# A change to a kernel

A Trainium2 kernel in Tile for eight cores. Each change is traced through the code before it is run; then its result is given, and at the end why.

## The inputs

From the reference program:

~~~python
kernel_name = 'mk_prb_d1_jaxref_r4_78d7f6'
_drawn_inputs = setup_float32
def setup_float32(seed: int=0):
    np.random.seed(seed)
    _w = jnp.asarray
    def _L0_attn_setup():
        import jax, jax.numpy as jnp
        import numpy as np
        D_MODEL = 256
        D_STATE = 16
        D_CONV = 4
        EXPAND = 2
        D_INNER = D_MODEL * EXPAND
        B_SZ = 2
        SEQ = 1024
        key = jax.random.key(0)
        ks = jax.random.split(key, 11)
        rn = lambda i, shape, scale=1.0: jax.random.normal(ks[i], shape, jnp.float32) * scale
        return {'x': rn(0, (B_SZ, SEQ, D_MODEL)), 'W_in': rn(1, (D_MODEL, D_INNER), D_MODEL ** (-0.5)), 'b_in': rn(2, (D_INNER,), 0.01), 'conv_w': rn(3, (D_INNER, 1, D_CONV), 0.1), 'conv_b': rn(4, (D_INNER,), 0.01), 'A': rn(5, (D_STATE, D_STATE), 0.1), 'Bp': rn(6, (D_STATE,)), 'Cp': rn(7, (D_STATE,)), 'Dp': rn(8, (1,)), 'W_out': rn(9, (D_INNER, D_MODEL), D_INNER ** (-0.5)), 'b_out': rn(10, (D_MODEL,), 0.01)}
    _L0_attn_in = _L0_attn_setup()
    def _L0_ffn_setup():
        import jax, jax.numpy as jnp
        import numpy as np
        NUM_HEADS = 16
        TOP_K = 2
        key = jax.random.key(0)
        ks = jax.random.split(key, 5)
        B, S, D, E = (4, 512, 256, 8)
        scale = 0.02
        return {'x': jax.random.normal(ks[0], (B, S, D), dtype=jnp.float32), 'W_qkv': jax.random.normal(ks[1], (D, 3 * D), dtype=jnp.float32) * scale, 'b_qkv': jnp.zeros((3 * D,), dtype=jnp.float32), 'W_gate': jax.random.normal(ks[2], (D, E), dtype=jnp.float32) * scale, 'b_gate': jnp.zeros((E,), dtype=jnp.float32), 'W_experts': jax.random.normal(ks[3], (E, D, D), dtype=jnp.float32) * scale, 'b_experts': jnp.zeros((E, D), dtype=jnp.float32)}
    _L0_ffn_in = _L0_ffn_setup()
    _d = {'L0_attn_x': _L0_attn_in['x'], 'L0_attn_W_in': _L0_attn_in['W_in'], 'L0_attn_b_in': _L0_attn_in['b_in'], 'L0_attn_conv_w': _L0_attn_in['conv_w'], 'L0_attn_conv_b': _L0_attn_in['conv_b'], 'L0_attn_A': _L0_attn_in['A'], 'L0_attn_Bp': _L0_attn_in['Bp'], 'L0_attn_Cp': _L0_attn_in['Cp'], 'L0_attn_Dp': _L0_attn_in['Dp'], 'L0_attn_W_out': _L0_attn_in['W_out'], 'L0_attn_b_out': _L0_attn_in['b_out'], 'L0_ffn_W_qkv': _L0_ffn_in['W_qkv'], 'L0_ffn_b_qkv': _L0_ffn_in['b_qkv'], 'L0_ffn_W_gate': _L0_ffn_in['W_gate'], 'L0_ffn_b_gate': _L0_ffn_in['b_gate'], 'L0_ffn_W_experts': _L0_ffn_in['W_experts'], 'L0_ffn_b_experts': _L0_ffn_in['b_experts']}
    _x0 = _d['L0_attn_x']
    _d['L0_attn_x'] = jax.random.normal(jax.random.fold_in(jax.random.key(0), 1), (8, 512, 256), dtype=_x0.dtype)
    del _x0
    return _d
def setup_float32(seed=0):
    import zlib
    import numpy as np
    out = dict(_drawn_inputs(seed))
    spreads = {'L0_ffn_b_qkv': (0.0, 0.1),
     'L0_ffn_b_gate': (0.0, 0.273),
     'L0_ffn_b_experts': (0.0, 0.361)}
    factors = {'L0_attn_b_in': 8.0, 'L0_attn_b_out': 6.082, 'L0_ffn_W_qkv': 4.433}
    for name, (base, spread) in spreads.items():
        noise = np.random.default_rng([zlib.crc32(name.encode()), seed]).standard_normal(out[name].shape)
        drawn = base * np.exp(spread * noise) if base else spread * noise
        out[name] = jnp.asarray(drawn.astype(out[name].dtype))
    for name, factor in factors.items():
        out[name] = (out[name] * factor).astype(out[name].dtype)
    return out
def setup_inputs():
    return {k: jnp.asarray(v).astype(jnp.bfloat16) for k, v in setup_float32(0).items()}
~~~

## The kernel

This version passes the check below. Lines that stand in the diff are not repeated here, as marked.

~~~python
import concourse.bass as bass
import concourse.tile as tile
from concourse import mybir
from concourse.libnrt import PhysicalAddress, get_dma_mask_from_physical, logical_to_physical_core_id
BF = mybir.dt.bfloat16
F32 = mybir.dt.float32
ALU = mybir.AluOpType
AF = mybir.ActivationFunctionType
AX = mybir.AxisListType
ENG = mybir.EngineType
ALL = ("core_a", "core_b", "hbm")
def input_shard_spec():
    return {"L0_attn_x": (ALL, None, None)}
def kernel(tc: tile.TileContext, ins: dict, outs: list) -> None:
    nc = tc.nc
# ... lines 16 to 26 stand in the diff
    ts = bass.ts
    with tc.collective(replica_groups=[list(range(8))], shared_outs=[e[:] for e in every], sems=4) as cc:
        for arm in tc.SwitchCoreId([ENG.Pool, ENG.SP], n=128):
            rank = arm.logical % 8
            base = arm.logical - rank
            dst = PhysicalAddress.from_phys(logical_to_physical_core_id(base))
            if rank == 0:
                cc.wait_entry_barrier(synchronizes=[e[:] for e in every])
                total = 0
                for r in range(1, 8):
                    m = get_dma_mask_from_physical(logical_to_physical_core_id(base + r), dst.phys)
                    total += bin(m).count("1")
                for s in range(4):
                    nc.sync.dma_start(out=out[0, ts(s, 128), :], in_=o_sb[s][:])
                    cc.wait_inc(cc.sems[s], total, acquire=[every[s][:]])
                    nc.sync.dma_start(out=out[1:8, ts(s, 128), :].rearrange("r p d -> p r d"), in_=every[s][:])
            else:
                mask = get_dma_mask_from_physical(int(arm) % 128, dst.phys)
# ... lines 45 to 50 stand in the diff
    kp = nc.dram_tensor("kp_scratch", [1, 640], BF)
    cd = nc.dram_tensor("c_scratch", [32, 128], BF)
    x = ins["L0_attn_x"]
    x_sb = cp.tile([128, 4, 256], BF, name="x_sb")
    xv = x[0, :, :].rearrange("(s p) d -> p s d", p=128)
    nc.sync.dma_start(out=x_sb[:, 0:2, :], in_=xv[:, 0:2, :])
    nc.scalar.dma_start(out=x_sb[:, 2:4, :], in_=xv[:, 2:4, :])
    a_bf = cp.tile([16, 32], BF, name="a_bf")
    A = ins["L0_attn_A"]
    nc.scalar.dma_start(out=a_bf[:, 0:16], in_=A[:, :])
    nc.scalar.dma_start(out=a_bf[:, 16:32], in_=A[:, :].rearrange("i j -> j i"))
    wqkv = cp.tile([128, 2, 768], BF, name="wqkv")
    wv = ins["L0_ffn_W_qkv"][:, :].rearrange("(c p) n -> p c n", p=128)
    nc.sync.dma_start(out=wqkv[:, :, 0:512], in_=wv[:, :, 0:512])
    bq_bf = cp.tile([128, 6], BF, name="bq_bf")
    nc.sync.dma_start(out=bq_bf[:], in_=ins["L0_ffn_b_qkv"][:].rearrange("(c p) -> p c", p=128))
    bc_bf = cp.tile([16, 2], BF, name="bc_bf")
    nc.sync.dma_start(out=bc_bf[:, 0:1], in_=ins["L0_attn_Bp"][:].unsqueeze(1))
    nc.sync.dma_start(out=bc_bf[:, 1:2], in_=ins["L0_attn_Cp"][:].unsqueeze(1))
    nc.sync.dma_start(out=wqkv[:, :, 512:768], in_=wv[:, :, 512:768])
    wones = cp.tile([128, 512], BF, name="wones")
    V.memset(wones[:], 1.0)
    ones = wones[:, 0:128]
    dum = cp.tile([128, 1], F32, name="dum")
    V.memset(dum[:], 0.0)
    zk = cp.tile([1, 128], BF, name="zk")
    V.memset(zk[:], 0.0)
    eps = cp.tile([128, 1], F32, name="eps")
    V.memset(eps[:], 1e-5)
    S.activation(out=dum[:], in_=dum[:], func=AF.Sqrt)
    ident = cp.tile([128, 128], BF, name="ident")
    P.affine_select(out=ident[:], in_=ones, pattern=[[-1, 128]], base=0, channel_multiplier=1,
                    compare_op=ALU.is_equal, fill=0.0)
    wg = cp.tile([128, 2, 8], BF, name="wg")
    P.dma_start(out=wg[:], in_=ins["L0_ffn_W_gate"][:, :].rearrange("(c p) n -> p c n", p=128))
    bg = cp.tile([128, 8], BF, name="bg")
    P.dma_start(out=bg[:], in_=ins["L0_ffn_b_gate"][:].unsqueeze(0).broadcast_to([128, 8]))
    ones_f = cp.tile([128, 4, 2], F32, name="ones_f")
    P.memset(ones_f[:], 1.0)
    blk = cp.tile([128, 4, 2], F32, name="blk")
    P.affine_select(out=blk[:], in_=ones_f[:], pattern=[[-32, 4], [-16, 2]], base=0, channel_multiplier=1,
                    compare_op=ALU.is_ge, fill=0.0)
    P.affine_select(out=blk[:], in_=blk[:], pattern=[[32, 4], [16, 2]], base=15, channel_multiplier=-1,
                    compare_op=ALU.is_ge, fill=0.0)
    vext = cp.tile([128, 4, 16, 17], BF, name="vext")
    P.memset(vext[:, :, :, 16:17], 1.0)
    S0 = cp.tile([16, 32], F32, name="S0")
    X = cp.tile([16, 16], F32, name="Xall")
    Y = cp.tile([16, 32], F32, name="Yall")
    P.tensor_copy(out=X[:, 0:1], in_=bc_bf[:, 0:1])
    P.tensor_copy(out=Y[:, 0:1], in_=bc_bf[:, 1:2])
    nc.sync.dma_start(out=kp[0:1, 0:128], in_=zk[:])
    d_bf = cp.tile([1, 1], BF, name="d_bf")
    nc.sync.dma_start(out=d_bf[:], in_=ins["L0_attn_Dp"][:].unsqueeze(1))
    cw_bf = cp.tile([128, 4, 4], BF, name="cw_bf")
    nc.sync.dma_start(out=cw_bf[:], in_=ins["L0_attn_conv_w"][:, 0, :].rearrange("(c p) j -> p c j", p=128))
    cb_bf = cp.tile([128, 4, 2], BF, name="cb_bf")
    nc.sync.dma_start(out=cb_bf[:, :, 0], in_=ins["L0_attn_conv_b"][:].rearrange("(c p) -> p c", p=128))
    nc.sync.dma_start(out=cb_bf[:, :, 1], in_=ins["L0_attn_b_in"][:].rearrange("(c p) -> p c", p=128))
    win = cp.tile([128, 2, 512], BF, name="win")
    nc.sync.dma_start(out=win[:], in_=ins["L0_attn_W_in"][:, :].rearrange("(c p) n -> p c n", p=128))
    wex = cp.tile([128, 8, 2, 256], BF, name="wex")
    for e2 in range(2):
# ... lines 114 to 144 stand in the diff
    rstd = cp.tile([128, 4], F32, name="rstd")
    xn = cp.tile([128, 4, 256], BF, name="xn")
    xnT = cp.tile([128, 2, 512], BF, name="xnT")
    for h in range(2):
        for s in (2 * h, 2 * h + 1):
            V.bn_stats(out=st6[:, s, :], in_=x_sb[:, s, :])
        for s in (2 * h, 2 * h + 1):
            V.bn_aggr(out=mv[:, s, :], in_=st6[:, s, :])
        S.activation(out=rstd[:, ts(h, 2)], in_=mv[:, ts(h, 2), 1], func=AF.Sqrt, bias=eps[:])
    S.activation(out=dum[:], in_=dum[:], func=AF.Exp)
    S.activation(out=S0[:], in_=a_bf[:], func=AF.Tanh)
    for h in range(2):
        V.reciprocal(out=rstd[:, ts(h, 2)], in_=rstd[:, ts(h, 2)])
        for s in (2 * h, 2 * h + 1):
            V.tensor_scalar(out=xn[:, s, :], in0=x_sb[:, s, :], scalar1=mv[:, s, 0:1], scalar2=rstd[:, s:s + 1],
                            op0=ALU.subtract, op1=ALU.mult)
    for h in range(2):
        tp = scp.tile([128, 2, 2, 128], BF, name="tp", tag="sc")
        for si in range(2):
            for c in range(2):
                T.transpose(out=tp[:, c, si, :], in_=xn[:, h * 2 + si, ts(c, 128)], identity=ident[:])
        dummy(2 - h)
        V.tensor_copy(out=xnT[:, :, ts(h, 256)], in_=tp[:].rearrange("p c s t -> p c (s t)"))
    mk = cp.tile([128, 2], F32, name="mk")
    bq = cp.tile([128, 6], F32, name="bq")
    V.tensor_reduce(out=mk[:], in_=blk[:].rearrange("p g e -> p e g"), axis=AX.X, op=ALU.add)
    V.tensor_copy(out=bq[:], in_=bq_bf[:])
# ... lines 172 to 220 stand in the diff
    gm = cp.tile([128, 4, 8], F32, name="gm")
    gi = cp.tile([128, 4, 8], mybir.dt.uint32, name="gi")
    gf = cp.tile([128, 4, 2], F32, name="gf")
    ge = cp.tile([128, 4, 8], F32, name="ge")
    sel = cp.tile([128, 4, 2, 8], F32, name="sel")
    gs = cp.tile([128, 4], F32, name="gs")
    cmb = cp.tile([128, 8, 4], BF, name="cmb")
    io_i = cp.tile([128, 8], mybir.dt.int32, name="io_i")
# ... lines 229 to 266 stand in the diff
    P.memset(upad[:, :, 0:8], 0.0)
    P.memset(brow[:], 0.0)
    P.memset(cT[:], 0.0)
    P.memset(cT[0:32, :], 1.0)
    jrev = cp.tile([128, 128], BF, name="jrev")
    P.affine_select(out=jrev[:], in_=ones, pattern=[[1, 128]], base=-127, channel_multiplier=1,
                    compare_op=ALU.is_equal, fill=0.0)
    nc.sync.dma_start(out=brow[0:8, :], in_=ins["L0_ffn_b_experts"][:, :])
    nc.sync.dma_start(out=brow[8:9, :], in_=ins["L0_attn_b_out"][:].unsqueeze(0))
    nc.sync.dma_start(out=brow[9:10, :], in_=ins["L0_ffn_b_qkv"][512:768].unsqueeze(0))
    cw = cp.tile([128, 4, 4], F32, name="cw")
# ... lines 278 to 424 stand in the diff
~~~

## The check

Each version is built for the chip and then run in the instruction-level simulator with its race detector on. The run must end, and the outputs must be finite and agree with the reference within bounds. A version can fail by a data race, a semaphore race, a deadlock, NaN or inf, wrong values, a read of memory that it has not written, or a refusal by the build. The simulator fills memory that was never written with NaN and refuses most reads of bytes that still belong to an earlier tile. Tile gives a tile its slot at its first write; tiles of one tag take their slots in the order in which the code first writes them, while other ready work may be reordered; a deadlock over slots is found when the kernel is built.

## Change 1, to the kernel above

~~~diff
--- before.py
+++ after.py
@@ -16,11 +16,11 @@
     with (
         tc.sbuf_pool(name="const", bufs=1) as cp,
         tc.sbuf_pool(name="work", bufs=2) as wp,
-        tc.sbuf_pool(name="pt", bufs=14) as ptp,
+        tc.sbuf_pool(name="pt", bufs=64) as ptp,
         tc.psum_pool(name="sc", bufs=5) as scp,
         tc.psum_pool(name="mm", bufs=1) as mmp,
     ):
-        if True:
+        with tc.manual_schedule(engines={ENG.PE, ENG.Activation, ENG.DVE, ENG.Pool, ENG.SP}):
             o_sb, every = _body(tc, nc, ins, cp, wp, ptp, scp, mmp)
             _gather(tc, nc, outs[0], o_sb, every)
 def _gather(tc, nc, out, o_sb, every):
@@ -45,6 +45,50 @@
                 for s in range(4):
                     cc.remote_dma(every[s][:, rank - 1, :], o_sb[s][:], remote_sem=cc.sems[s],
                                   pid=dst.pnc, routing_id=dst.rid, dma_engine_mask=mask)
+POOL_CONV = (0,)
+class _Stage:
+    def __init__(self, name, engs, fn, deps, alloc, free, prio, bonus, lag):
+        self.name, self.engs, self.fn, self.deps = name, engs, fn, deps
+        self.alloc, self.free, self.prio, self.bonus, self.lag = alloc, free, prio, bonus, lag
+    def run(self):
+        self.fn(self.eng, self.bank)
+def _order(stages, clock, banks):
+    clock, banks = dict(clock), dict(banks)
+    lat = 0.12
+    done, order, todo = {}, [], list(stages)
+    holder = {h: b for b, h in banks.items() if isinstance(h, str)}
+    while todo:
+        best = None
+        for t in todo:
+            if any(d not in done for d in t.deps):
+                continue
+            bank, ready = None, 0.0
+            if t.alloc:
+                free = [(at, b) for b, at in banks.items() if not isinstance(at, str)]
+                if not free:
+                    continue
+                ready, bank = min(free)
+            for eng, cost in t.engs.items():
+                at = max([clock[eng], ready] + [done[d][0] + (lat if done[d][1] != eng else 0.06) for d in t.deps])
+                key = (at - t.bonus + (cost if len(t.engs) > 1 else 0.0) * 0.5, t.prio)
+                if at <= clock[eng] + t.bonus:
+                    key = (clock[eng], t.prio)
+                if best is None or key < best[0]:
+                    best = (key, t, eng, cost, at, bank)
+        _, t, eng, cost, at, bank = best
+        t.eng, t.bank = eng, bank
+        end = at + cost
+        clock[eng] = end
+        done[t.name] = (end + t.lag, eng)
+        if t.alloc:
+            holder[t.alloc] = bank
+            banks[bank] = t.alloc
+        if t.free:
+            banks[holder.pop(t.free)] = end + lat
+        t.at = at
+        order.append(t)
+        todo.remove(t)
+    return order
 def _body(tc, nc, ins, cp, wp, ptp, scp, mmp):
     ts = bass.ts
     V, P, S, T = nc.vector, nc.gpsimd, nc.scalar, nc.tensor
@@ -114,31 +158,12 @@
         nc.sync.dma_start(out=wex[:, ts(e2, 4), :, :],
                           in_=ins["L0_ffn_W_experts"][ts(e2, 4), :, :].rearrange("e (c p) n -> p e c n", p=128))
     wout = cp.tile([128, 4, 256], BF, name="wout")
-    def general(shape, dt=F32, tag="gen"):
-        return mmp.tile(shape, dt, name=tag, tag=tag)
-    warm = general([128, 512], tag="acc")
+    def general(shape, dt=F32, bank=0):
+        return mmp.tile(shape, dt, name=f"b{bank}", tag=f"b{bank}")
+    warm = general([128, 512], bank=2)
     def dummy(n):
         for _ in range(n):
             T.matmul(warm[:, 0:256], lhsT=ones, rhs=wones[:, 0:256], start=True, stop=True)
-    st = {"S": S0}
-    def chain(step, tag="acc"):
-        small = general([16, 64], tag=tag)
-        sc_ = st["S"]
-        PW, PT = sc_[:, 0:16], sc_[:, 16:32]
-        if step < 8:
-            T.matmul(small[:, 0:16], lhsT=PT, rhs=PW, start=True, stop=True)
-            T.matmul(small[:, 16:32], lhsT=PW, rhs=PT, start=True, stop=True)
-        n = 2 ** step if step < 4 else 2 ** (step - 4)
-        if step < 4:
-            T.matmul(small[:, 32:32 + n], lhsT=PT, rhs=X[:, 0:n], start=True, stop=True)
-        else:
-            T.matmul(small[:, 32:32 + n], lhsT=PW, rhs=Y[:, 0:n], start=True, stop=True)
-        if step < 8:
-            s2 = cp.tile([16, 32], F32, name=f"S{step + 1}")
-            V.tensor_copy(out=s2[:], in_=small[:, 0:32])
-            st["S"] = s2
-        dst = X if step < 4 else Y
-        V.tensor_copy(out=dst[:, n:2 * n], in_=small[:, 32:32 + n])
     dummy(18)
     st6 = cp.tile([128, 4, 6], F32, name="st6")
     mv = cp.tile([128, 4, 2], F32, name="mv")
@@ -172,49 +197,82 @@
     qT = [cp.tile([128, 512], BF, name=f"qT{m}") for m in range(2)]
     kT = [[cp.tile([128, 512], BF, name=f"kT{m}{e}") for e in range(2)] for m in range(2)]
     qk_ps = {}
-    def qk_mm(m):
-        ps = qk_ps[m] = (general([128, 512], tag="gen"), general([128, 512], tag="moe"))
+    def qk_mm(m, w, bank):
+        ps = qk_ps[m, w] = general([128, 512], bank=bank)
         for h in range(2):
-            for w in (1, 0):
-                for c in range(2):
-                    T.matmul(ps[w][:, ts(h, 256)], lhsT=wqkv[:, c, w * 256 + m * 128:w * 256 + (m + 1) * 128],
-                             rhs=xnT[:, c, ts(h, 256)], start=(c == 0), stop=(c == 1))
+            for c in range(2):
+                T.matmul(ps[:, ts(h, 256)], lhsT=wqkv[:, c, w * 256 + m * 128:w * 256 + (m + 1) * 128],
+                         rhs=xnT[:, c, ts(h, 256)], start=(c == 0), stop=(c == 1))
+    def bias_evac(eng, out, ps, bias):
+        if eng == "ACT":
+            S.activation(out=out, in_=ps, func=AF.Identity, bias=bias)
+        else:
+            V.tensor_scalar(out=out, in0=ps, scalar1=bias, scalar2=None, op0=ALU.add)
+    def q_evac(m, eng):
+        bias_evac(eng, qT[m][:], qk_ps[m, 0][:], bq[:, m:m + 1])
     def k_evac(m, e):
-        V.tensor_scalar(out=kT[m][e][:], in0=qk_ps[m][1][:], scalar1=bq[:, 2 + m:3 + m],
+        V.tensor_scalar(out=kT[m][e][:], in0=qk_ps[m, 1][:], scalar1=bq[:, 2 + m:3 + m],
                         scalar2=mk[:, e:e + 1], op0=ALU.add, op1=ALU.mult)
+    st = {"S": S0}
+    stages = []
+    def add(name, eng, cost, fn, deps=(), alloc=None, free=None, prio=50, bonus=0.0, lag=0.0):
+        stages.append(_Stage(name, eng if isinstance(eng, dict) else {eng: cost}, fn, tuple(deps), alloc, free, prio,
+                             bonus, lag))
     t_att = cp.tile([128, 4, 256], F32, name="t_att")
-    pts = {}
-    def batch(k):
+    pts, units, accs = {}, {}, {}
+    def scores(k):
         s, m, e = k // 4, (k // 2) % 2, k % 2
-        units = [scp.tile([128, 4, 128], F32, name="s_ps", tag="sc") for _ in range(4)]
+        for r in range(4):
+            units[k, r] = scp.tile([128, 4, 128], F32, name="s_ps", tag="sc")
         for kt in range(4):
             for r in range(4):
-                T.matmul(units[r][:, kt, :], lhsT=kT[m][e][32 * r:32 * r + 32, ts(kt, 128)],
+                T.matmul(units[k, r][:, kt, :], lhsT=kT[m][e][32 * r:32 * r + 32, ts(kt, 128)],
                          rhs=qT[m][32 * r:32 * r + 32, ts(s, 128)], start=True, stop=True)
+    def exps(k, r):
+        pt = pts[k, r] = ptp.tile([128, 4, 128], BF, name="pt")
+        S.activation(out=pt[:], in_=units.pop((k, r))[:], func=AF.Exp, scale=0.25)
+    def pv(i, e, bank):
+        m = i % 2
+        if e == 0:
+            accs[i] = general([128, 8, 17], bank=bank)
+        acc = accs[i]
         for r in range(4):
-            pt = ptp.tile([128, 4, 128], BF, name="pt")
-            S.activation(out=pt[:], in_=units[r][:], func=AF.Exp, scale=0.25)
-            pts[4 * k + r] = pt
-    def pv(i):
+            pt = pts.pop((2 * i + e, r))
+            hl = 2 * r + e
+            for kt in range(4):
+                T.matmul(acc[:, hl, :], lhsT=pt[:, kt, :], rhs=vext[:, kt, m * 8 + hl, :],
+                         start=(kt == 0), stop=(kt == 3))
+    def norm(i):
         s, m = i // 2, i % 2
-        acc = general([128, 8, 17], tag="acc")
-        for e in range(2):
-            for r in range(4):
-                pt = pts.pop(8 * i + 4 * e + r)
-                hl = 2 * r + e
-                for kt in range(4):
-                    T.matmul(acc[:, hl, :], lhsT=pt[:, kt, :], rhs=vext[:, kt, m * 8 + hl, :],
-                             start=(kt == 0), stop=(kt == 3))
+        acc = accs.pop(i)
         rc = wp.tile([128, 8], F32, name="rc")
         V.reciprocal(out=rc[:], in_=acc[:, :, 16])
         V.tensor_tensor(out=t_att[:, s, ts(m, 128)].rearrange("p (h d) -> p h d", d=16),
                         in0=acc[:, :, 0:16], in1=rc[:].unsqueeze(2).to_broadcast([128, 8, 16]), op=ALU.mult)
-    tasks = []
-    def task(cost, slot=0):
-        def deco(f):
-            tasks.append((cost, slot, f))
-            return f
-        return deco
+    add("k01", "DVE", 0.72, lambda e, b: k_evac(0, 1), free="k0", prio=5)
+    add("q1mm", "PE", 0.55, lambda e, b: qk_mm(1, 0, b), alloc="q1", prio=10)
+    add("k1mm", "PE", 0.55, lambda e, b: qk_mm(1, 1, b), alloc="k1", prio=10)
+    add("q1", {"ACT": 0.57, "DVE": 0.66}, 0, lambda e, b: q_evac(1, e), ["q1mm"], free="q1", prio=10)
+    add("k10", "DVE", 0.72, lambda e, b: k_evac(1, 0), ["k1mm"], prio=10)
+    add("k11", "DVE", 0.72, lambda e, b: k_evac(1, 1), ["k1mm", "k10"], free="k1", prio=20)
+    for k in range(16):
+        kk = ("", "k01", "k10", "k11")[k % 4]
+        deps = [kk] if kk else []
+        if (k // 2) % 2:
+            deps.append("q1")
+        if k:
+            deps.append(f"E{k - 1}.2")
+        if k == 0:
+            deps.append("start")
+        add(f"S{k}", "PE", 0.48, lambda e, b, k=k: scores(k), deps, prio=0, bonus=0.3)
+        for r in range(4):
+            add(f"E{k}.{r}", "ACT", 0.478, lambda e, b, k=k, r=r: exps(k, r), [f"S{k}"], prio=2, bonus=0.1)
+    for i in range(8):
+        for e_ in range(2):
+            deps = ["V0", "V1", f"E{2 * i + e_}.3"] + ([f"P{i}.0"] if e_ else [])
+            add(f"P{i}.{e_}", "PE", 0.43, lambda e, b, i=i, e_=e_: pv(i, e_, b), deps,
+                alloc=None if e_ else f"acc{i}", prio=31 if i < 7 else 3)
+        add(f"N{i}", "DVE", 0.35, lambda e, b, i=i: norm(i), [f"P{i}.1"], free=f"acc{i}", prio=8)
     cbc = cp.tile([128, 8, 512], BF, name="cbc")
     xc = [[cp.tile([128, 2, 256], BF, name=f"xc{h}{e}") for e in range(8)] for h in range(2)]
     g = cp.tile([128, 4, 8], F32, name="g")
@@ -229,38 +287,49 @@
     io_f = cp.tile([128, 8], F32, name="io_f")
     P.iota(io_i[:], pattern=[[1, 8]], base=0, channel_multiplier=0)
     P.tensor_copy(out=io_f[:], in_=io_i[:])
-    qk_mm(0)
-    S.activation(out=qT[0][:], in_=qk_ps[0][0][:], func=AF.Identity, bias=bq[:, 0:1])
-    k_evac(0, 0)
-    chain(0)
-    batch(0)
-    k_evac(0, 1)
-    lg = general([128, 4, 8])
-    for s in range(4):
-        for c in range(2):
-            T.matmul(lg[:, s, :], lhsT=xnT[:, c, ts(s, 128)], rhs=wg[:, c, :], start=(c == 0), stop=(c == 1))
-    V.tensor_tensor(out=g[:], in0=lg[:], in1=bg[:].unsqueeze(1).to_broadcast([128, 4, 8]), op=ALU.add)
-    chain(1)
-    for s in range(4):
-        V.max(out=gm[:, s, :], in_=g[:, s, :])
-    V.tensor_tensor(out=ge[:], in0=g[:], in1=gm[:, :, 0:1].to_broadcast([128, 4, 8]), op=ALU.subtract)
-    S.activation(out=ge[:], in_=ge[:], func=AF.Exp)
-    qk_mm(1)
-    chain(2)
-    S.activation(out=qT[1][:], in_=qk_ps[1][0][:], func=AF.Identity, bias=bq[:, 1:2])
-    k_evac(1, 0)
-    batch(1)
-    chain(3)
-    for s in range(4):
-        V.max_index(out=gi[:, s, :], in_max=gm[:, s, :], in_values=g[:, s, :])
-    V.tensor_copy(out=gf[:], in_=gi[:, :, 0:2])
-    V.tensor_tensor(out=sel[:], in0=gf[:].unsqueeze(3).to_broadcast([128, 4, 2, 8]),
-                    in1=io_f[:].unsqueeze(1).unsqueeze(1).to_broadcast([128, 4, 2, 8]), op=ALU.is_equal)
-    V.tensor_reduce(out=gs[:], in_=ge[:], axis=AX.X, op=ALU.add)
-    V.reciprocal(out=gs[:], in_=gs[:])
-    V.tensor_tensor(out=ge[:], in0=ge[:], in1=gs[:].unsqueeze(2).to_broadcast([128, 4, 8]), op=ALU.mult)
-    V.tensor_tensor(out=sel[:, :, 0, :], in0=sel[:, :, 0, :], in1=sel[:, :, 1, :], op=ALU.add)
-    V.tensor_tensor(out=cmb[:].rearrange("p e s -> p s e"), in0=ge[:], in1=sel[:, :, 0, :], op=ALU.mult)
+    def gate_mm(b):
+        lg = st["lg"] = general([128, 4, 8], bank=b)
+        for s in range(4):
+            for c in range(2):
+                T.matmul(lg[:, s, :], lhsT=xnT[:, c, ts(s, 128)], rhs=wg[:, c, :], start=(c == 0), stop=(c == 1))
+    def gate_max():
+        V.tensor_tensor(out=g[:], in0=st["lg"][:], in1=bg[:].unsqueeze(1).to_broadcast([128, 4, 8]), op=ALU.add)
+        for s in range(4):
+            V.max(out=gm[:, s, :], in_=g[:, s, :])
+        V.tensor_tensor(out=ge[:], in0=g[:], in1=gm[:, :, 0:1].to_broadcast([128, 4, 8]), op=ALU.subtract)
+    def gate_top2():
+        for s in range(4):
+            V.max_index(out=gi[:, s, :], in_max=gm[:, s, :], in_values=g[:, s, :])
+        V.tensor_copy(out=gf[:], in_=gi[:, :, 0:2])
+        V.tensor_tensor(out=sel[:], in0=gf[:].unsqueeze(3).to_broadcast([128, 4, 2, 8]),
+                        in1=io_f[:].unsqueeze(1).unsqueeze(1).to_broadcast([128, 4, 2, 8]), op=ALU.is_equal)
+        V.tensor_tensor(out=sel[:, :, 0, :], in0=sel[:, :, 0, :], in1=sel[:, :, 1, :], op=ALU.add)
+    def gate_comb():
+        V.tensor_reduce(out=gs[:], in_=ge[:], axis=AX.X, op=ALU.add)
+        V.reciprocal(out=gs[:], in_=gs[:])
+        V.tensor_tensor(out=ge[:], in0=ge[:], in1=gs[:].unsqueeze(2).to_broadcast([128, 4, 8]), op=ALU.mult)
+        V.tensor_tensor(out=cmb[:].rearrange("p e s -> p s e"), in0=ge[:], in1=sel[:, :, 0, :], op=ALU.mult)
+    def c_tr(b):
+        cps = st["cps"] = general([32, 128], BF, bank=b)
+        T.transpose(out=cps[:], in_=cmb[:].rearrange("p e s -> p (e s)"), identity=ident[:])
+    def c_out():
+        csb = cp.tile([32, 128], BF, name="csb")
+        V.tensor_copy(out=csb[:], in_=st["cps"][:])
+        nc.sync.dma_start(out=cd[:, :], in_=csb[:])
+        for h in range(2):
+            nc.sync.dma_start(out=cbc[:, :, ts(h, 256)],
+                              in_=cd[:, :].rearrange("(e h s) t -> e h (s t)", e=8, h=2)[:, h, :].unsqueeze(0)
+                              .broadcast_to([128, 8, 256]))
+        nc.sync.dma_start(out=cT[0:8, :], in_=cd[:, :].rearrange("(e s) t -> e (s t)", e=8))
+        nc.sync.dma_start(out=wout[:], in_=ins["L0_attn_W_out"][:, :].rearrange("(c p) n -> p c n", p=128))
+    add("lg", "PE", 0.35, lambda e, b: gate_mm(b), alloc="lg", prio=6)
+    add("gmax", "DVE", 0.75, lambda e, b: gate_max(), ["lg"], free="lg", prio=7)
+    add("gexp", "ACT", 0.12, lambda e, b: S.activation(out=ge[:], in_=ge[:], func=AF.Exp), ["gmax"], prio=1)
+    add("gtop", "DVE", 0.75, lambda e, b: gate_top2(), ["gmax"], prio=6)
+    add("gcmb", "DVE", 0.6, lambda e, b: gate_comb(), ["gtop", "gexp"], prio=6)
+    add("ctr", "PE", 0.15, lambda e, b: c_tr(b), ["gcmb"], alloc="cps", prio=4)
+    add("cout", "DVE", 0.15, lambda e, b: c_out(), ["ctr"], free="cps", prio=4, lag=5.9)
+    add("cbc1", "SP", 0.1, lambda e, b: None, ["cout"], lag=1.7)
     brow = cp.tile([128, 256], BF, name="brow")
     cT = cp.tile([128, 512], BF, name="cT")
     upad = cp.tile([128, 4, 520], BF, name="upad")
@@ -278,147 +347,168 @@
     cb = cp.tile([128, 4, 2], F32, name="cb")
     V.tensor_copy(out=cb[:], in_=cb_bf[:])
     V.tensor_copy(out=cw[:], in_=cw_bf[:])
-    def c_task():
-        cps = general([32, 128], BF)
-        T.transpose(out=cps[:], in_=cmb[:].rearrange("p e s -> p (e s)"), identity=ident[:])
-        csb = cp.tile([32, 128], BF, name="csb")
-        V.tensor_copy(out=csb[:], in_=cps[:])
-        nc.sync.dma_start(out=cd[:, :], in_=csb[:])
-        nc.sync.dma_start(out=cbc[:].rearrange("p e t -> p (e t)"),
-                          in_=cd[:, :].rearrange("r t -> (r t)").unsqueeze(0).broadcast_to([128, 4096]))
-        nc.sync.dma_start(out=cT[0:8, :], in_=cd[:, :].rearrange("(e s) t -> e (s t)", e=8))
-        nc.sync.dma_start(out=wout[:], in_=ins["L0_attn_W_out"][:, :].rearrange("(c p) n -> p c n", p=128))
-    def v_task(s2):
-        ps = general([128, 2, 256], tag="moe")
+    def v_mm(s2, b):
+        ps = st["v", s2] = general([128, 2, 256], bank=b)
         for si in range(2):
             for c in range(2):
                 T.matmul(ps[:, si, :], lhsT=xnT[:, c, ts(s2 * 2 + si, 128)], rhs=wqkv[:, c, 512:768],
                          start=(c == 0), stop=(c == 1))
-        V.tensor_copy(out=vext[:, 2 * s2:2 * s2 + 2, :, 0:16], in_=ps[:].rearrange("p s (h d) -> p s h d", d=16))
+    def copy(eng, out, in_):
+        if eng == "ACT":
+            S.copy(out=out, in_=in_)
+        else:
+            V.tensor_copy(out=out, in_=in_)
+    def v_evac(s2, eng):
+        copy(eng, vext[:, 2 * s2:2 * s2 + 2, :, 0:16], st["v", s2][:].rearrange("p s (h d) -> p s h d", d=16))
+    for s2 in range(2):
+        add(f"Vmm{s2}", "PE", 0.53, lambda e, b, s2=s2: v_mm(s2, b), alloc=f"V{s2}", prio=11)
+        add(f"V{s2}", {"DVE": 0.6, "ACT": 0.55}, 0, lambda e, b, s2=s2: v_evac(s2, e), [f"Vmm{s2}"], free=f"V{s2}", prio=11)
+    def chain_mm(step, b):
+        ps = st["ch"] = general([16, 64], bank=b)
+        PW, PT = st["S"][:, 0:16], st["S"][:, 16:32]
+        if step < 8:
+            T.matmul(ps[:, 0:16], lhsT=PT, rhs=PW, start=True, stop=True)
+            T.matmul(ps[:, 16:32], lhsT=PW, rhs=PT, start=True, stop=True)
+        n = 2 ** (step % 4) if step < 8 else 16
+        if step < 4:
+            T.matmul(ps[:, 32:32 + n], lhsT=PT, rhs=X[:, 0:n], start=True, stop=True)
+        else:
+            T.matmul(ps[:, 32:32 + n], lhsT=PW, rhs=Y[:, 0:n], start=True, stop=True)
+    def chain_cp(step):
+        ps = st["ch"]
+        n = 2 ** (step % 4) if step < 8 else 16
+        if step < 8:
+            s2 = st["S"] = cp.tile([16, 32], F32, name=f"S{step + 1}")
+            V.tensor_copy(out=s2[:], in_=ps[:, 0:32])
+        dst = X if step < 4 else Y
+        V.tensor_copy(out=dst[:, n:2 * n], in_=ps[:, 32:32 + n])
+    def k_mm(b):
+        st["kps"] = general([32, 16], bank=b)
+        T.matmul(st["kps"][:], lhsT=Y[:], rhs=X[:], start=True, stop=True)
+    def k_out():
+        kf = cp.tile([32, 16], F32, name="kf")
+        V.tensor_copy(out=kf[:], in_=st["kps"][:])
+        V.tensor_tensor(out=kf[0:1, 0:1], in0=kf[0:1, 0:1], in1=d_bf[:], op=ALU.add)
+        kb = cp.tile([32, 16], BF, name="kb")
+        V.tensor_scalar(out=kb[:], in0=kf[:], scalar1=0.5, scalar2=None, op0=ALU.mult)
+        nc.scalar.dma_start(out=kp[0:1, 128:640].rearrange("a (j i) -> (a j) i", i=16), in_=kb[:])
+        hk = st["hk"] = cp.tile([128, 512], BF, name="hk")
+        src = kp[0:1, 0:512]
+        nc.sync.dma_start(out=hk[:], in_=bass.AP(tensor=src.tensor, offset=1, ap=[[1, 128], [1, 512]]))
+    for i in range(9):
+        add(f"cm{i}", "PE", 0.16, lambda e, b, i=i: chain_mm(i, b), [f"cc{i - 1}"] if i else ["start"], alloc=f"ch{i}",
+            prio=1, lag=0.1)
+        add(f"cc{i}", "DVE", 0.17, lambda e, b, i=i: chain_cp(i), [f"cm{i}"], free=f"ch{i}", prio=1)
+    add("km", "PE", 0.1, lambda e, b: k_mm(b), ["cc8"], alloc="km", prio=1, lag=0.1)
+    add("ko", "DVE", 0.35, lambda e, b: k_out(), ["km"], free="km", prio=1, lag=5.2)
+    G = cp.tile([128, 512], BF, name="G")
+    def g_mm(b):
+        st["g"] = general([128, 512], bank=b)
+        T.matmul(st["g"][:], lhsT=jrev[:], rhs=st["hk"][:], start=True, stop=True)
+    add("gm", "PE", 0.27, lambda e, b: g_mm(b), ["ko"], alloc="gm", prio=35)
+    add("G", {"DVE": 0.6, "ACT": 0.5}, 0, lambda e, b: copy(e, G[:], st["g"][:]), ["gm"], free="gm", prio=12)
     yc = {}
     vc = [cp.tile([128, 512], BF, name=f"vc{c}") for c in range(4)]
     vn = cp.tile([128, 4, 512], BF, name="vn")
-    def u_task(c):
-        ps = general([128, 512])
+    yT = [cp.tile([128, 512], BF, name=f"yT{c}") for c in range(4)]
+    def u_mm(c, b):
+        ps = st["u", c] = general([128, 512], bank=b)
         for k in range(2):
             T.matmul(ps[:], lhsT=win[:, k, ts(c, 128)], rhs=xnT[:, k, :], start=(k == 0), stop=(k == 1))
-        if c < 2:
-            S.activation(out=upad[:, c, 8:520], in_=ps[:], func=AF.Identity, bias=cb[:, c, 1:2])
+    def conv_v(c, j):
+        if j == 0:
+            yc[c] = cp.tile([128, 512], F32, name=f"yconv{c}")
+            V.tensor_scalar(out=yc[c][:], in0=upad[:, c, 5:517], scalar1=cw[:, c, 0:1], scalar2=cb[:, c, 0:1],
+                            op0=ALU.mult, op1=ALU.add)
         else:
-            V.tensor_scalar(out=upad[:, c, 8:520], in0=ps[:], scalar1=cb[:, c, 1:2], scalar2=None, op0=ALU.add)
-    def conv(c, eng, steps):
-        if 0 in steps:
-            yc[c] = wp.tile([128, 512], F32, name="yconv" if eng is V else "yconvp")
-        y = yc[c]
-        if 0 in steps:
-            eng.tensor_scalar(out=y[:], in0=upad[:, c, 5:517], scalar1=cw[:, c, 0:1], scalar2=cb[:, c, 0:1],
-                              op0=ALU.mult, op1=ALU.add)
-        for j in range(1, 4):
-            if j not in steps:
-                continue
-            if eng is P:
-                t = wp.tile([128, 512], F32, name="tconv")
-                P.tensor_scalar(out=t[:], in0=upad[:, c, 5 + j:517 + j], scalar1=cw[:, c, j:j + 1], scalar2=1.0,
-                                op0=ALU.mult, op1=ALU.mult)
-                P.tensor_tensor(out=y[:] if j < 3 else vc[c][:], in0=t[:], in1=y[:], op=ALU.add)
-                continue
-            eng.scalar_tensor_tensor(out=y[:] if j < 3 else vc[c][:], in0=upad[:, c, 5 + j:517 + j],
-                                   scalar=cw[:, c, j:j + 1], in1=y[:], op0=ALU.mult, op1=ALU.add)
-    def tr_task(c):
-        ps = general([128, 4, 128], BF)
+            V.scalar_tensor_tensor(out=yc[c][:] if j < 3 else vc[c][:], in0=upad[:, c, 5 + j:517 + j],
+                                   scalar=cw[:, c, j:j + 1], in1=yc[c][:], op0=ALU.mult, op1=ALU.add)
+    def conv_p(c, j):
+        if j == 0:
+            yc[c] = cp.tile([128, 512], F32, name=f"yconv{c}")
+            P.tensor_scalar(out=yc[c][:], in0=upad[:, c, 5:517], scalar1=cw[:, c, 0:1], scalar2=cb[:, c, 0:1],
+                            op0=ALU.mult, op1=ALU.add)
+        else:
+            t = wp.tile([128, 512], F32, name="tconv")
+            P.tensor_scalar(out=t[:], in0=upad[:, c, 5 + j:517 + j], scalar1=cw[:, c, j:j + 1], scalar2=1.0,
+                            op0=ALU.mult, op1=ALU.mult)
+            P.tensor_tensor(out=yc[c][:] if j < 3 else vc[c][:], in0=t[:], in1=yc[c][:], op=ALU.add)
+    def tr_mm(c, b):
+        ps = st["t", c] = general([128, 4, 128], BF, bank=b)
         for a in range(4):
             T.transpose(out=ps[:, a, :], in_=vc[c][:, ts(a, 128)], identity=ident[:])
-        V.tensor_copy(out=vn[:, :, ts(c, 128)], in_=ps[:])
-    G = cp.tile([128, 512], BF, name="G")
-    def kfin():
-        small = general([32, 16], tag="moe")
-        T.matmul(small[:], lhsT=Y[:], rhs=X[:], start=True, stop=True)
-        kf = cp.tile([32, 16], F32, name="kf")
-        V.tensor_copy(out=kf[:], in_=small[:])
-        V.tensor_tensor(out=kf[0:1, 0:1], in0=kf[0:1, 0:1], in1=d_bf[:], op=ALU.add)
-        kb = cp.tile([32, 16], BF, name="kb")
-        V.tensor_scalar(out=kb[:], in0=kf[:], scalar1=0.5, scalar2=None, op0=ALU.mult)
-        nc.sync.dma_start(out=kp[0:1, 128:640].rearrange("a (j i) -> (a j) i", i=16), in_=kb[:])
-        hk = cp.tile([128, 512], BF, name="hk")
-        src = kp[0:1, 0:512]
-        nc.sync.dma_start(out=hk[:], in_=bass.AP(tensor=src.tensor, offset=1, ap=[[1, 128], [1, 512]]))
-        st["hk"] = hk
-    def g_task():
-        gps = general([128, 512])
-        T.matmul(gps[:], lhsT=jrev[:], rhs=st["hk"][:], start=True, stop=True)
-        V.tensor_copy(out=G[:], in_=gps[:])
-    yT = [cp.tile([128, 512], BF, name=f"yT{c}") for c in range(4)]
-    def z_task(c):
-        ps = general([128, 512])
+    def z_mm(c, b):
+        ps = st["z", c] = general([128, 512], bank=b)
         for a in range(4):
             T.matmul(ps[:, 128 * a:512], lhsT=vn[:, a, ts(c, 128)], rhs=G[:, 0:512 - 128 * a],
                      start=(a == 0), stop=(a == 3), skip_group_check=True)
-        th = wp.tile([128, 512], F32, name="th")
-        S.activation(out=th[:], in_=ps[:], func=AF.Tanh)
-        V.scalar_tensor_tensor(out=yT[c][:], in0=th[:], scalar=1.0, in1=ps[:], op0=ALU.add, op1=ALU.mult)
+    def z_tanh(c):
+        th = st["th", c] = wp.tile([128, 512], F32, name="th")
+        S.activation(out=th[:], in_=st["z", c][:], func=AF.Tanh)
+    for c in range(4):
+        pool = c in POOL_CONV
+        add(f"um{c}", "PE", 0.53, lambda e, b, c=c: u_mm(c, b), alloc=f"u{c}", prio=16 + c)
+        add(f"u{c}", {"ACT": 0.62, "DVE": 0.66}, 0,
+            lambda e, b, c=c: bias_evac(e, upad[:, c, 8:520], st["u", c][:], cb[:, c, 1:2]), [f"um{c}"],
+            free=f"u{c}", prio=16 + c)
+        for j in range(4):
+            deps = [f"u{c}"] if j == 0 else [f"cv{c}.{j - 1}"]
+            if pool:
+                add(f"cv{c}.{j}", "POOL", 0.75 if j == 0 else 2.0, lambda e, b, c=c, j=j: conv_p(c, j), deps, prio=10 + c)
+            else:
+                add(f"cv{c}.{j}", "DVE", 0.46 if j == 0 else 0.67, lambda e, b, c=c, j=j: conv_v(c, j), deps, prio=20 + c)
+        add(f"tm{c}", "PE", 0.28, lambda e, b, c=c: tr_mm(c, b), [f"cv{c}.3"], alloc=f"t{c}", prio=32)
+        add(f"t{c}", "DVE", 0.33, lambda e, b, c=c: V.tensor_copy(out=vn[:, :, ts(c, 128)], in_=st["t", c][:]),
+            [f"tm{c}"], free=f"t{c}", prio=9)
+        add(f"zm{c}", "PE", 0.66, lambda e, b, c=c: z_mm(c, b), [f"t{c}", "G"], alloc=f"z{c}", prio=34)
+        add(f"th{c}", "ACT", 0.478, lambda e, b, c=c: z_tanh(c), [f"zm{c}"], prio=1)
+        add(f"y{c}", "DVE", 0.6, lambda e, b, c=c: V.scalar_tensor_tensor(
+            out=yT[c][:], in0=st["th", c][:], scalar=1.0, in1=st["z", c][:], op0=ALU.add, op1=ALU.mult), [f"th{c}"],
+            free=f"z{c}", prio=9)
     base = [cp.tile([128, 256], F32, name=f"base{s}") for s in range(4)]
+    o_sb = [cp.tile([128, 256], BF, name=f"o_sb{s}") for s in range(4)]
+    every = [cp.tile([128, 7, 256], BF, name=f"every{s}") for s in range(4)]
     def moe_mul(h, e, eng):
-        eng.tensor_tensor(out=xc[h][e][:], in0=xnT[:, :, ts(h, 256)],
-                          in1=cbc[:, e, ts(h, 256)].unsqueeze(1).to_broadcast([128, 2, 256]), op=ALU.mult)
-    mo = {}
-    def moe_mm(s, part, last):
-        if part == 0:
-            mo[s] = general([128, 256], tag="moe")
-        half = mo[s][:]
+        (V if eng == "DVE" else P).tensor_tensor(
+            out=xc[h][e][:], in0=xnT[:, :, ts(h, 256)],
+            in1=cbc[:, e, ts(h, 256)].unsqueeze(1).to_broadcast([128, 2, 256]), op=ALU.mult)
+    def moe_mm(s, part, b):
         h, si = s // 2, s % 2
         if part == 0:
-            T.matmul(half, lhsT=cT[:, ts(s, 128)], rhs=brow[:], start=True, stop=False, skip_group_check=True)
+            st["m", s] = general([128, 256], bank=b)
+        ps = st["m", s]
         for e in range(4 * part, 4 * part + 4):
             for c in range(2):
-                T.matmul(half, lhsT=xc[h][e][:, c, ts(si, 128)], rhs=wex[:, e, c, :], start=False,
-                         stop=(last and e == 7 and c == 1), skip_group_check=True)
-        if last and part == 1:
-            V.tensor_tensor(out=base[s][:], in0=half, in1=x_sb[:, s, :], op=ALU.add)
-    def wout_mm(s, accumulate):
-        half = (mo[s] if accumulate else general([128, 256], tag="moe"))[:]
+                T.matmul(ps[:], lhsT=xc[h][e][:, c, ts(si, 128)], rhs=wex[:, e, c, :],
+                         start=(e == 0 and c == 0), stop=False)
+        if part == 1:
+            T.matmul(ps[:], lhsT=cT[:, ts(s, 128)], rhs=brow[:], start=False, stop=True)
+    def wout_mm(s, b):
+        ps = st["w", s] = general([128, 256], bank=b)
         for c in range(4):
-            T.matmul(half, lhsT=yT[c][:, ts(s, 128)], rhs=wout[:, c, :], start=(c == 0 and not accumulate),
-                     stop=(c == 3), skip_group_check=True)
-        V.tensor_tensor(out=base[s][:], in0=half, in1=x_sb[:, s, :] if accumulate else base[s][:], op=ALU.add)
-    o_sb = [cp.tile([128, 256], BF, name=f"o_sb{s}") for s in range(4)]
-    every = [cp.tile([128, 7, 256], BF, name=f"every{s}") for s in range(4)]
-    def final(s):
-        V.tensor_tensor(out=o_sb[s][:], in0=t_att[:, s, :], in1=base[s][:], op=ALU.add)
-    def muls(h, es, eng):
-        for e in es:
-            moe_mul(h, e, eng)
-    def seq(slot, *fs):
-        for f in fs:
-            task(0, slot)(f)
-    seq(1, lambda: chain(4), c_task, lambda: u_task(0), lambda: conv(0, P, range(4)), lambda: k_evac(1, 1),
-        lambda: chain(5))
-    seq(2, lambda: u_task(1), lambda: v_task(0), lambda: chain(6), lambda: conv(1, P, range(4)), lambda: v_task(1),
-        lambda: chain(7))
-    seq(3, lambda: u_task(2), lambda: chain(8, "moe"))
-    seq(4, kfin, lambda: u_task(3), lambda: conv(2, V, range(4)))
-    seq(5, lambda: conv(3, V, range(4)))
-    seq(6, lambda: tr_task(2), lambda: muls(0, range(8), V), g_task)
-    seq(7, lambda: moe_mm(0, 0, True), lambda: tr_task(3), lambda: tr_task(0))
-    seq(8, lambda: z_task(2), lambda: moe_mm(0, 1, True))
-    seq(9, lambda: muls(1, range(0, 8), P), lambda: tr_task(1), lambda: moe_mm(1, 0, True), lambda: z_task(3))
-    seq(10, lambda: z_task(0), lambda: moe_mm(1, 1, True))
-    seq(11, lambda: z_task(1), lambda: moe_mm(2, 0, False))
-    seq(12, lambda: moe_mm(2, 1, False), lambda: wout_mm(2, True), lambda: wout_mm(0, False))
-    seq(13, lambda: wout_mm(1, False), lambda: (final(0), final(1)), lambda: moe_mm(3, 0, False))
-    seq(14, lambda: moe_mm(3, 1, False), lambda: wout_mm(3, True))
-    run = 0
-    done_pv = 0
-    tasks.sort(key=lambda t: t[1])
-    for k in range(1, 16):
-        if k > 1:
-            batch(k)
-        if k >= 3 and k % 2 == 1:
-            pv(done_pv)
-            done_pv += 1
-        while run < len(tasks) and tasks[run][1] <= k:
-            tasks[run][2]()
-            run += 1
-    final(2)
-    pv(done_pv)
-    final(3)
+            T.matmul(ps[:], lhsT=yT[c][:, ts(s, 128)], rhs=wout[:, c, :], start=(c == 0), stop=(c == 3))
+    def accum(s, key, first):
+        V.tensor_tensor(out=base[s][:], in0=st[key, s][:], in1=x_sb[:, s, :] if first else base[s][:], op=ALU.add)
+    for h in range(2):
+        for e_ in range(8):
+            add(f"x{h}.{e_}", {"DVE": 0.335} if h == 0 else {"POOL": 1.107}, 0, lambda e, b, h=h, e_=e_: moe_mul(h, e_, e),
+                ["cbc1" if h else "cout"], prio=19 if h == 0 else 25)
+    for s in range(4):
+        h = s // 2
+        add(f"M{s}.0", "PE", 1.05, lambda e, b, s=s: moe_mm(s, 0, b), [f"x{h}.{i}" for i in range(4)], alloc=f"m{s}",
+            prio=60 + s)
+        add(f"M{s}.1", "PE", 1.18, lambda e, b, s=s: moe_mm(s, 1, b), [f"M{s}.0"] + [f"x{h}.{i}" for i in range(4, 8)],
+            prio=33)
+        add(f"B{s}", "DVE", 0.335, lambda e, b, s=s: accum(s, "m", True), [f"M{s}.1"], free=f"m{s}", prio=9)
+        add(f"W{s}", "PE", 0.53, lambda e, b, s=s: wout_mm(s, b), [f"B{s}"] + [f"y{c}" for c in range(4)], alloc=f"w{s}", prio=50)
+        add(f"A{s}", "DVE", 0.335, lambda e, b, s=s: accum(s, "w", False), [f"W{s}", f"B{s}"], free=f"w{s}", prio=9)
+        add(f"F{s}", "DVE", 0.335, lambda e, b, s=s: V.tensor_tensor(
+            out=o_sb[s][:], in0=t_att[:, s, :], in1=base[s][:], op=ALU.add), [f"A{s}", f"N{2 * s}", f"N{2 * s + 1}"], prio=14)
+    qk_mm(0, 1, 1)
+    qk_mm(0, 0, 0)
+    q_evac(0, "ACT")
+    k_evac(0, 0)
+    add("start", "PE", 0.0, lambda e, b: None, prio=0, lag=0.1)
+    for t in _order(stages, {"PE": 7.5, "ACT": 8.0, "DVE": 8.15, "POOL": 9.0, "SP": 9.0}, {0: 8.0, 1: "k0", 2: 7.0}):
+        t.run()
     return o_sb, every
~~~

### Trace

1. The hunks in order.
 - `pt` pool: 14 to 64 slots. `if True` becomes `tc.manual_schedule` over five engines.
 - New `_Stage` and `_order`: a Python list scheduler over engine clocks and three PSUM banks.
 - `general` now takes `bank`, with tags `b0`, `b1`, `b2`; `warm` sits on bank 2. The old `chain` goes.
 - `qk_mm`, `q_evac`, `scores`, `exps`, `pv`, `norm` become stages. Gate, combine transpose, `c_out` (with `cbc` loaded in two halves), v, chain, `k_out` (`kb` stored from `nc.scalar`), G, u, conv, transposes, z, MoE, output projection and final follow.
 - `yc` moves from `wp` to `cp`. `moe_mm` puts its bias matmul last. `wout_mm` always opens its own bank.
 - The tail emits `qk_mm(0,1,1)`, `qk_mm(0,0,0)`, two evacuations, then the ordered stages.

2. Space. PSUM: 5 `sc` slots plus `b0`, `b1`, `b2` at one slot each is 8 banks; the largest tile, [128,512] F32, is 2048 B. SBUF: a `pt` tile is 4·128·2 = 1024 B, so 64 take 65536 B. The big `cp` tiles per partition: `xc` 16384, `every` 14336, `wex` 8192, `cbc` 8192, `yc` 8192, and `upad`, `vn`, `vc`, `yT`, `kT`, `t_att`, `base` about 4 KiB each. With the small ones and `wp` the sum is near 180 KiB. The Trainium skill's SBUF page gives about 208 KiB usable; the margin is tens of KiB.

3. Can `_order` run out of candidates, leaving `best` None? That needs all three banks held by holders that each wait for another bank.
 - `acc{i}` is freed by `N{i}`, after `P{i}.1`, after `E{2i+1}.3`, after a score stage. Score stages need `k01`, `k10`, `k11`, `q1`.
 - For i=0, S1 needs only `k01`, which allocates nothing. For i=1, `P1.0` already needs E2.3, so `k10` and `q1` are done; S3 needs `k11`, which needs only `k1mm` and `k10`. For i=7 no score dependency allocates a bank.
 - `m{s}` waits for x stages, which need `cout`; `M{s}.0` itself needed x stages, so `cps` was already returned. `z`, `u`, `t`, `ch`, `w`, `V`, `lg`, `gm` and `km` are each freed by an evacuation that needs no bank.
 Every holder can finish alone, so the list empties.

4. Do the bank numbers match the tile slots? At the start `{0: 8.0, 1: "k0", 2: 7.0}`: bank 1 holds `qk_ps[0,1]` until `k01` with `free="k0"`. Bank 0's reader `q_evac(0,"ACT")` is emitted before the loop; bank 2's `warm` has no `dummy` call after it. A bank becomes a candidate only when the freeing stage is placed in `order`, so its last read precedes the next first write in code. The double reader `k10`/`k11` is chained by `["k1mm", "k10"]`; for z, `y{c}` follows `th{c}` and frees. `st["ch"]` is overwritten only after `cc{i-1}`.

5. The `sc` pool: five slots, four taken at once by `scores`. S0 takes four. S1 has dependency `E0.2`, so units 0, 1, 2 of k=0 have readers ahead of it, leaving one in use: 1+4 = 5. Could `E{k}.1` overtake `E{k-1}.3` and break this? Both run on ACT with prio 2 and bonus 0.1; the older has no later ready time and stands earlier in `todo`, and `key < best[0]` keeps the first on a tie. So exponentials come out in order for k=1, 8 and 15. Each unit is a different bank, so the four row tiles do not share one.

6. `pt` reuse: 16·4 = 64 tiles for 64 slots, so none is reused. `pv(i,e)` pops `(2i+e, r)`; its dependency `E{2i+e}.3` follows r=0..2. With k = 2i+e, s = i//2 and m = i%2 agree with `scores`: k=15 gives s=3, m=1, e=1, i=7.

7. `th` has two `wp` slots, and three z banks could be live. If `th2` precedes `y0` in code, ACT waits for DVE's `y0`. Does DVE hold anything before `y0` that needs a later ACT instruction? `y` has prio 9 and becomes the next DVE pick once th0 has ended, ahead of convs at 20 and up. A DVE stage put between would need an ACT result from after `th2` to be ready before `y0` is taken, while only N at 8 and the chain at 1 (and the gate) outrank it. Also `z` arrivals are spaced by convs of about 2.5 on DVE. No cycle emerges from these times. `tconv` and `rc` live on one engine within one stage.

8. Reads before writes, by name. `km` needs `cc8`, so X and Y are full: steps 0..3 fill X to 16 columns; 4..7 fill Y to 16; step 8 uses n=16 and fills 16:32. `hk` is made in `k_out`, and `gm` depends on `ko`. `zm{c}` contracts over the four `a` slices of columns `ts(c,128)` of `vn`, written by `t{c}`; G is a dependency. `x0.*` depend on `cout` and `x1.*` on `cbc1`; both halves of `cbc` are issued inside `c_out`. Row e·4+2h+s equals the `(e h s)` split, so `cbc[:, e, ts(h,256)]` gets 256 right weights. `cT`, `brow` and `wout` are written before any M or W in code. `F{s}` waits for `A{s}` and both N.

9. `kb` is now stored from the ACT queue while `hk` is read from SP. Does lost queue order matter? The DMA page of the Trainium skill says the same queue never ordered such a pair; only the completion semaphore does. The write covers `kp` 128..639, the read 1..639 through a tensor-based AP on the same `kp`, so the order rests on Tile's access tracking. The issuing ACT waits for DVE's `kb`, whose producers are all earlier in code.

10. Accumulation. `moe_mm` opens with e=0, c=0, continues in part 1 with start False, and closes with `cT`/`brow`. Other stages between use other banks, and the skill's PSUM page limits a clear to the written bank. `acc` groups run kt 0..3 unbroken, so a later start clears only bits of finished groups. `base` = m + x, then + w, the same sum as before. Dropping the v bias from v still works through `brow` row 9.

11. New operands. `S.copy` and `S.activation` read PSUM into SBUF, legal for ACT. Pool gets only SBUF operands in `conv_p` and `moe_mul`; the `{"POOL"}` stages never touch PSUM. Tanh and y both read bank z, but y consumes `th`, so they do not coincide.

12. With program order fixed per engine, every wait points to an earlier stage in `order`, except the possible `th` slot wait of step 7. No fault was found. The riskiest access is the `hk` load of `kp` across queues, closed by tracked accesses on `kp` in `k_out`; next is slot turnover in `sc`, closed by `deps.append(f"E{k - 1}.2")`. The forecast is a pass, with some doubt about how the builder treats `_gather` inside the manual schedule.

Verdict before the run: it passes the check (chance of passing: 80 in 100).

### Result

The version passed the check.

## Why change 1 passed

A near version deadlocked:

~~~text
concourse.bass_interp.DeadlockException: Deadlock detected!
Tile pt_529 (needed by I-530, InstActivation from kernel.py::233) is waiting for a slot of tag 'pt' (without tag= or offset=, a tile's tag is its name) of pool 'pt' (bufs=14); all of that tag's slots are held by pt_338, pt_349, pt_365, pt_387, pt_395, pt_409, pt_417, pt_424, pt_459, pt_465, pt_481, pt_503, pt_510, pt_520.
Tile s_ps_538 (needed by I-542, InstMatmult from kernel.py::229) is waiting for a slot of tag 'sc' of pool 'sc' (bufs=5); all of that tag's slots are held by s_ps_485, s_ps_486, s_ps_535, s_ps_536, s_ps_537.
[cut]
~~~

From that version to this one (the hunks that bear on the fault; 5 others are left out):

~~~diff
--- before.py
+++ after.py
@@ -17,5 +17,5 @@
         tc.sbuf_pool(name="const", bufs=1) as cp,
         tc.sbuf_pool(name="work", bufs=2) as wp,
-        tc.sbuf_pool(name="pt", bufs=14) as ptp,
+        tc.sbuf_pool(name="pt", bufs=64) as ptp,
         tc.psum_pool(name="sc", bufs=5) as scp,
         tc.psum_pool(name="mm", bufs=1) as mmp,
@@ -272,5 +272,5 @@
             deps = ["V0", "V1", f"E{2 * i + e_}.3"] + ([f"P{i}.0"] if e_ else [])
             add(f"P{i}.{e_}", "PE", 0.43, lambda e, b, i=i, e_=e_: pv(i, e_, b), deps,
-                alloc=None if e_ else f"acc{i}", prio=40 if i < 7 else 3)
+                alloc=None if e_ else f"acc{i}", prio=31 if i < 7 else 3)
         add(f"N{i}", "DVE", 0.35, lambda e, b, i=i: norm(i), [f"P{i}.1"], free=f"acc{i}", prio=8)
     cbc = cp.tile([128, 8, 512], BF, name="cbc")
~~~

The place most likely to break was slot turnover under a fixed instruction order. With `tc.manual_schedule`, a tile that needs a slot when none of its tag is free waits until an earlier holder has had its last use in that order. The near version had `bufs=14` for `pt`, and its `P{i}.{e}` stages had `prio=40`, so `_order`, which models the three `mm` banks but not `pt` slots, let exponentials run far ahead of their `pv` readers. The message lists fourteen `pt` tiles as holders while `pt_529`, made in `pt = pts[k, r] = ptp.tile(...)`, waits for a slot at its first write. Its `S.activation` therefore cannot read its score tile, and `s_ps_538` waits in turn on the five `sc` slots. The rest of the cycle is cut; likely the PE, held at I-542, stands ahead of the `pv` matmuls that would release a `pt` slot.

This version sets `tc.sbuf_pool(name="pt", bufs=64)`. `exps` runs 16·4 = 64 times, so every `pt` tile has its own slot and none waits, whatever order `_order` chooses. The `prio=31` also moves `pv` earlier, but only the slot count removes the wait for certain. The `sc` pool keeps five slots; `deps.append(f"E{k - 1}.2")`, with the exponentials emitted in order, puts three of the previous four reads ahead of each new score stage. The rule comes from the message and the code.

The trace in hindsight. The forecast was right. Step 6 decided it: 16·4 = 64 tiles for 64 slots, so no reuse. Step 5 covers the other tag in the message.

Step 12's "every wait points to an earlier stage in `order`, except the possible `th` slot wait" holds here, but not by the work of `_order`, which tracks no `pt`, `th`, `rc` or `sc` slots. A `pt` wait pointed forward in the near version; with 64 slots there is no `pt` wait here.

Step 7 guessed at the emitted order of `th` and `y`; the pass settles that no build deadlock arose there. Its list of DVE stages that outrank `y` is incomplete, since `k01` has `prio=5`, and its spacing by DVE convs leaves out conv 0, which `POOL_CONV = (0,)` puts on Pool. Step 2's "near 180 KiB" was not added up in full; the build accepted the space. Step 9 rested on Tile's tracking of `kp`; the simulator reported no race, and the chip is not run. The doubt about `_gather` inside the manual schedule is settled for build and simulator.

To carry over. When a change fixes the instruction order with a hand-written scheduler, list every pool tag the scheduler does not model and check that its slots cover all tiles, or that each slot's last reader precedes the next first write in that order.
